# A change to a kernel

A Trainium2 kernel in raw Bass. Each change is traced through the code before it is run; then its result is given, and at the end why.

## The inputs

The reference program's inputs, by name, type and shape:

~~~text
x: float32 [64, 128, 256]
adj: int32 [64, 128, 128]
L0_gnn_attn_w: float32 [3, 512]
L0_gnn_attn_b: float32 [3]
L0_gnn_W1: float32 [3, 256, 1024]
L0_gnn_b1: float32 [3, 1024]
L0_gnn_W2: float32 [3, 1024, 256]
L0_gnn_b2: float32 [3, 256]
L0_gnn_g1: float32 [3, 256]
L0_gnn_beta1: float32 [3, 256]
L0_gnn_g2: float32 [3, 256]
L0_gnn_beta2: float32 [3, 256]
L1_gnn_W: float32 [256, 256]
L1_gnn_a: float32 [512, 1]
L2_gnn_weights: float32 [2, 256, 256]
L2_gnn_bias: float32 [16, 256]
L3_gnn_W: float32 [256, 256]
L3_gnn_b: float32 [256]
L3_gnn_attn: float32 [256, 256]
~~~

## The kernel

This version passes the check below. Parts that the changes do not touch are left out, as marked.

~~~python
import concourse.bass as bass
from concourse import mybir
from contextlib import ExitStack
F32, F16, BF16, I32 = mybir.dt.float32, mybir.dt.float16, mybir.dt.bfloat16, mybir.dt.int32
ALU, ACT, AX = mybir.AluOpType, mybir.ActivationFunctionType, mybir.AxisListType
B, N, D = 64, 128, 256
G = 4
NG = B // G
T = G * N
L = 3
KD = D // 128
H = 4 * D
KH = H // 128
STEPS = L * NG
EPS = 1e-5
SLOPE = 0.2
FAR = 9e15
WS = 64.0
HB = 3
PT_AT = 2
AGG_AT = 6
def first_network(nc, xs, ident, half, bank, x, adj, attn_w, attn_b, w1, b1_down, w2, b2, g1, beta1, g2, beta2, g1_down, beta1_down):
    ctx = ExitStack()
    with ctx:
        def sb(name, shape, dt=F32):
            return ctx.enter_context(nc.sbuf_tensor(name, shape, dt))
        def sem(name):
            return ctx.enter_context(nc.semaphore(name))
# ... lines 29 to 71 left out
        def pair(banks, g):
            return banks[g // 2][:, (g % 2) * D:(g % 2 + 1) * D]
        par_in = sem("par_in")
# ... lines 75 to 117 left out
        def _(eng):
            def load_w(l):
                eng.dma_start(stage[:, 0:2048].rearrange("p (k h) -> p k h", k=KD),
                              w1[l].rearrange("(k p) h -> p k h", p=128)).then_inc(w_in[0], 16)
                eng.dma_start(stage[:, 2048:4096].rearrange("p (k d) -> p k d", k=KH),
                              w2[l].rearrange("(k p) d -> p k d", p=128)).then_inc(w_in[1], 16)
            def load_adj(g, b):
                eng.dma_start(adji[:, b, :, :], adj[g].rearrange("g i j -> i g j")).then_inc(adj_in[b], 16)
            def load_x(g, b):
                eng.dma_start(xs[:, g, :, :], x[g].rearrange("g n d -> n g d")).then_inc(x_in[b], 16)
            load_w(0)
            load_adj(0, 0)
            load_adj(1, 1)
            load_x(0, 0)
            load_x(1, 1)
            for g in range(2, NG):
                eng.wait_ge(adj_used, g - 1)
                load_adj(g, g % 2)
            for l in range(1, L):
                eng.wait_ge(w_used, (KD + 1) * l)
                eng.wait_ge(w_split, (KD + 1) * l)
                eng.wait_ge(shift_ready, l)
                load_w(l)
            for g in range(NG):
                eng.wait_ge(x_in[g % 2], 16 * (g // 2 + 1))
                eng.sem_inc(x_ready, 1)
                if g + 2 < NG:
                    load_x(g + 2, g % 2)
            with eng.Fori(NG, STEPS) as s:
                eng.wait_ge(x_stored, s - (NG - 1))
                eng.sem_inc(x_ready, 1)
        @block.gpsimd
        def _(eng):
            eng.memset(ident[:, :], 0.0).then_inc(init_chain, 1)
            eng.memset(half[:, :], -0.5).then_inc(const_ready, 1)
            eng.wait_ge(init_chain, 1)
            eng.affine_select(out=ident[:, :], in_=ident[:, :], compare_op=ALU.not_equal, fill=1.0,
                              base=0, pattern=[[-1, 128]], channel_multiplier=1).then_inc(const_ready, 1)
            for tile, src in ((aw, attn_w), (g1b, g1), (betab, beta1), (junk_b2, b2), (g2b, g2), (beta2b, beta2)):
                eng.dma_start(tile[:, :, :], src.partition_broadcast(128)).then_inc(par_in, 16)
            eng.dma_start(ab[:, :], attn_b.partition_broadcast(128)).then_inc(par_in, 16)
            for tile, src in ((b1c, b1_down), (g1c, g1_down), (beta1c, beta1_down)):
                eng.dma_start(tile[:, :, :], src).then_inc(par_in, 16)
            eng.wait_ge(par_in, 16 * 10)
            eng.tensor_tensor(out=betab[:, :, :], in0=betab[:, :, :], in1=junk_b2[:, :, :], op=ALU.add)\
               .then_inc(hb_chain, 1)
            def wide(t, l):
                return t[:, l, :].unsqueeze(1).to_broadcast([128, G, D])
            def root(var_ready, rstd_ready, ve, rstd, s):
                eng.wait_ge(var_ready, s + 1)
                eng.tensor_tensor(out=rstd[:, :], in0=ve[:, :], in1=half[:, :], op=ALU.pow).then_inc(rstd_ready, 1)
            def gain1(s, l):
                eng.wait_ge(z_ready, s + 1)
                eng.tensor_tensor(out=hb[:, s & 1, :, :], in0=z[:, :, :], in1=wide(g1b, l), op=ALU.mult)\
                   .then_inc(hb_chain, 1)
                eng.wait_ge(hb_chain, s + 2)
                eng.tensor_tensor(out=hb[:, s & 1, :, :], in0=hb[:, s & 1, :, :], in1=wide(betab, l), op=ALU.add)\
                   .then_inc(hb_ready, 1)
            def gain2(s, slot, l):
                eng.wait_ge(z2_ready, s + 1)
                eng.tensor_tensor(out=xs[:, slot, :, :], in0=z2[:, :, :], in1=wide(g2b, l), op=ALU.mult)\
                   .then_inc(x_chain, 1)
                eng.wait_ge(x_chain, s + 1)
                eng.tensor_tensor(out=xs[:, slot, :, :], in0=xs[:, slot, :, :], in1=wide(beta2b, l), op=ALU.add)\
                   .then_inc(x_stored, 1)
            root(var1_ready, rstd1_ready, ve1, rstd1, 0)
            gain1(0, 0)
            def step(t, first=False, last=False):
                if not first:
                    u = t - 1
                    root(var2_ready, rstd2_ready, ve2, rstd2, u)
                    gain2(u, u & (NG - 1), layer(u))
                if not last:
                    s = t + 1
                    root(var1_ready, rstd1_ready, ve1, rstd1, s)
                    gain1(s, layer(s))
            step(0, first=True)
            with eng.Fori(1, STEPS - 1) as t:
                step(t)
            step(STEPS - 1, last=True)
            root(var2_ready, rstd2_ready, ve2, rstd2, STEPS - 1)
            gain2(STEPS - 1, NG - 1, L - 1)
# ... lines 200 to 210 left out
            def exps(s):
                eng.wait_ge(scores_ready, s + 1)
                for g in range(G):
                    ins = eng.activation(v[:, g, :], v[:, g, :], ACT.Exp, bias=nm[:, g:g + 1],
                                         accum_out=rs[:, g:g + 1])
                ins.then_inc(exp_done, 1)
# ... lines 217 to 253 left out
            def spread(s):
                eng.wait_ge(cols_done, 2 * G * (s + 1))
                for g in range(G):
                    ins = eng.matmul(sp[:, g * N:(g + 1) * N], sij[:, G + g:G + g + 1].to_broadcast([128, 128]),
                                     ident[:, :], start=True, stop=True)
                ins.then_inc(spread_ready, 1)
# ... lines 260 to 264 left out
            def gather(s, slot, first=False):
                eng.wait_ge(pt_copied, s + 1)
                eng.wait_ge(x_ready, s + 1)
                if not first:
                    eng.wait_ge(htl_done, KD * s)
                for g in range(G):
                    eng.matmul(pair(agg, g), pts[:, g, :], xs[:, slot, g, :], start=True, stop=True)\
                       .then_inc(agg_ready, 1)
# ... lines 273 to 321 left out
            def step(t, l, first=False, more=2):
                up(t, l, first, more)
                for g in range(G):
                    down(t, l, g, first)
                    if g == 1 and more >= 2:
                        spread(t + 2)
                    if g == G - 2 and more >= 1:
                        heads(t + 1)
# ... lines 330 to 399 left out
            def moments(zt, st, mv, ve, chain, base, var_ready):
                for g in range(G):
                    eng.wait_ge(chain, base + G + g)
                    eng.bn_stats(st[:, g, :], zt[:, g, :]).then_inc(chain, 1)
                    if g:
                        ins = eng.bn_aggr(mv[:, g - 1, :], st[:, g - 1, :])
                ins.then_inc(chain, 1)
                eng.wait_ge(chain, base + 2 * G + 1)
                eng.tensor_scalar(ve[:, 0:G - 1], mv[:, 0:G - 1, 1], EPS, None, ALU.add)
                eng.bn_aggr(mv[:, G - 1, :], st[:, G - 1, :]).then_inc(chain, 1)
                eng.wait_ge(chain, base + 2 * G + 2)
                eng.tensor_scalar(ve[:, G - 1:G], mv[:, G - 1:G, 1], EPS, None, ALU.add).then_inc(var_ready, 1)
# ... lines 412 to 468 left out
            def step(t, first=False, more=2):
                if not first:
                    residual2(t - 1, 1)
                    norm2(t - 1)
                gelu_low(t, 0)
                gelu_low(t, 1)
                if not first:
                    norm2_end(t - 1)
                for m in range(2, KH):
                    gelu_low(t, m)
                    if m >= KH - 1 - G and m < KH - 1 and more >= 2:
                        cols(t + 2, (t + 2) & (NG - 1), layer(t + 2), [m - (KH - 1 - G)])
                if more >= 1:
                    recip(t + 1)
                    gathered(t + 1, (t + 1) & (NG - 1))
                    norm1(t + 1)
                if more >= 2:
                    scores(t + 2, layer(t + 2))
                if more >= 1:
                    norm1_end(t + 1)
                if more >= 2:
                    scores_end(t + 2, (t + 2) & (NG - 1))
                if more >= 1:
                    head_low(t + 1)
                residual2(t, 0, first)
# ... lines 494 to 501 left out
def wait(eng, sem, value):
    if not isinstance(value, int) or value > 0:
        eng.wait_ge(sem, value)
def other_networks(nc, xs, ident, half, bank, x, adj, w1g, a1g, w2g, bias, w3, b3_down, b3, attn3, out):
    ctx = ExitStack()
    with ctx:
        def sb(name, shape, dt=F32):
            return ctx.enter_context(nc.sbuf_tensor(name, shape, dt))
        sems = {}
        def sem(name):
            sems[name] = ctx.enter_context(nc.semaphore(name))
            return sems[name]
        wf = sb("wf", [128, KD, D])
        ab2 = sb("ab2", [128, 2, D])
        wa = sb("wa", [128, KD, 2])
        wm2 = sb("wm2", [128, 2, KD, D])
        wm = sb("wm", [128, KD, D])
        biasm = sb("biasm", [128, D])
        wb = sb("wb", [128, KD, D])
        wat = sb("wat", [128, KD, D])
        bb = sb("bb", [128, D])
        bc = sb("bc", [128, KD])
        identb = sb("identb", [128, 128], BF16)
        pick = sb("pick", [128, 4, 32], BF16)
        xin = sb("xin", [128, 2, G, D])
        adji = sb("adji2", [128, 2, G, N], I32)
        lab = sb("lab", [128, 4, G, N], BF16)
        r1 = sb("r1", [128, G, D])
        u1 = sb("u1", [128, G, D])
        u1t = sb("u1t", [128, KD, T])
        wh = sb("wh", [128, G, D])
        ec = sb("ec", [128, 2 * G])
# ... lines 534 to 542 left out
        negf = sb("negf", [128, G, D])
        posf = sb("posf", [128, G, D])
        r2 = sb("r2", [128, G, D])
        u2 = sb("u2", [128, G, D])
        u2t = sb("u2t", [128, KD, T])
        labt = sb("labt", [128, T], BF16)
        hot = sb("hot", [128, 16, T], BF16)
        cnt = sb("cnt", [128, T])
        r3 = sb("r3", [128, G, D])
        u3 = sb("u3", [128, G, D])
        u3t = sb("u3t", [128, KD, T])
        hh = sb("hh", [128, G, D])
        hht = sb("hht", [128, KD, T])
        hat = sb("hat", [128, KD, T])
# ... lines 557 to 561 left out
        ptb = sb("ptb", [128, G, N])
        negb = sb("negb", [128, G, D])
        posb = sb("posb", [128, G, D])
        y = sb("y", [128, G, D])
        class Norm:
            def __init__(self, name):
                self.st = sb(name + "_st", [128, G, 6])
                self.mv = sb(name + "_mv", [128, G, 2])
# ... lines 570 to 579 left out
        n1, n2, n3, n4 = Norm("n1"), Norm("n2"), Norm("n3"), Norm("n4")
        fp, fs = bank[0:2], bank[2]
        mp = bank[3:5]
        bp, bs = bank[5:7], bank[7]
        def pair(banks, g):
            return banks[g // 2][:, (g % 2) * D:(g % 2 + 1) * D]
        def flat(t):
            return t[:, :, :].rearrange("p a b -> p (a b)")
        def half_of(t, i):
            return t[:, 2 * i:2 * i + 2, :].rearrange("p g d -> p (g d)")
        par_in = sem("par2_in")
# ... lines 591 to 598 left out
        u1_turned, u1t_done = sem("u1_turned"), sem("u1t_done")
# ... lines 600 to 610 left out
        fneg, fpos, fexpn = sem("fneg"), sem("fpos"), sem("fexpn")
        fsum = sem("fsum")
        u2_raw = sem("u2_raw")
        lab_turned, labt_done = sem("lab_turned"), sem("labt_done")
        hot_ready = sem("hot_ready")
        cnt_ready, cnt_done = sem("cnt_ready"), sem("cnt_done")
        u2_turned, u2t_done = sem("u2_turned"), sem("u2t_done")
        mout = sem("mout")
        r3_ready = sem("r3_ready")
        u3_turned, u3t_done = sem("u3_turned"), sem("u3t_done")
        hht_ready, hht_done = sem("hht_ready"), sem("hht_done")
        hat_ready, hat_done = sem("hat_ready"), sem("hat_done")
        hh_ready, hh_done = sem("hh_ready"), sem("hh_done")
# ... lines 624 to 628 left out
        bturn, bturn_done = sem("bturn"), sem("bturn_done")
        bagg = sem("bagg")
        bneg, bpos, bexpn = sem("bneg"), sem("bpos"), sem("bexpn")
        bsum = sem("bsum")
        y_raw = sem("y_raw")
        out_done = sem("out_done")
        block = ctx.enter_context(nc.Block())
        def steps(eng, step):
            for i in range(-3, 1):
                step(i)
            with eng.Fori(1, NG - 3) as i:
                step(i)
            for i in range(NG - 3, NG + 1):
                step(i)
        def there(s):
            return not isinstance(s, int) or 0 <= s < NG
        @block.sync
        def _(eng):
            for dst, src in (
                (wf[:, :, :], w1g.rearrange("(k p) o -> p k o", p=128)),
                (ab2[:, :, :], a1g.partition_broadcast(128)),
                (wm2[:, :, :, :].rearrange("p w k o -> p (w k) o"), w2g.rearrange("(w k p) o -> p (w k) o", p=128, k=KD)),
                (wb[:, :, :], w3.rearrange("(k p) o -> p k o", p=128)),
                (wat[:, :, :], attn3.rearrange("(k p) o -> p k o", p=128)),
                (bb[:, :], b3.partition_broadcast(128)),
                (bc[:, :], b3_down),
            ):
                eng.dma_start(dst, src).then_inc(par_in, 16)
            eng.wait_ge(const_ready, 1)
            for c in range(4):
                eng.dma_start(biasm[32 * c:32 * c + 4, :], bias[c]).then_inc(par_in, 16)
            def load(s, b):
                eng.dma_start(adji[:, b, :, :], adj[s].rearrange("g i j -> i g j")).then_inc(adj_in[b], 16)
                eng.dma_start(xin[:, b, :, :], x[s].rearrange("g n d -> n g d")).then_inc(x_in[b], 16)
            def store(s):
                eng.wait_ge(n4.done, s + 1)
                eng.dma_start(out[s].rearrange("g n d -> n g d"), y[:, :, :]).then_inc(out_done, 16)
            load(0, 0)
            load(1, 1)
            for s in range(2, 6):
                eng.wait_ge(lab_ready, s - 1)
                eng.wait_ge(r1_ready, s - 1)
                load(s, s % 2)
            with eng.Fori(0, (NG - 6) // 2) as h:
                for b in range(2):
                    eng.wait_ge(lab_ready, 2 * h + 5 + b)
                    eng.wait_ge(r1_ready, 2 * h + 5 + b)
                    load(2 * h + 6 + b, b)
                    store(2 * h + b)
            for s in range(NG - 6, NG):
                store(s)
            eng.wait_ge(out_done, 16 * NG)
        @block.gpsimd
        def _(eng):
            eng.memset(biasm[:, :], 0.0).then_inc(const_ready, 1)
            eng.memset(pick[:, :, :], 0.0).then_inc(pick_chain, 1)
            eng.tensor_copy(identb[:, :], ident[:, :]).then_inc(const_ready, 1)
            eng.wait_ge(pick_chain, 1)
            eng.affine_select(out=pick[:, :, :], in_=pick[:, :, :], compare_op=ALU.not_equal, fill=1.0,
                              base=0, pattern=[[1, 4], [-1, 32]], channel_multiplier=0).then_inc(const_ready, 1)
            def root(n, s, shift=False):
                if there(s):
                    eng.wait_ge(n.var_ready, s + 1)
                    eng.tensor_tensor(out=n.rstd[:, :], in0=n.ve[:, :], in1=half[:, :], op=ALU.pow)\
                       .then_inc(n.rstd_ready, 1)
                    if shift:
                        eng.tensor_scalar(n.drop[:, :], n.mv[:, :, 0], -1.0, None, ALU.mult)\
                           .then_inc(n.drop_ready, 1)
                        eng.wait_ge(n.rstd_ready, s + 1)
                        eng.wait_ge(n.drop_ready, s + 1)
                        eng.tensor_tensor(out=n.shift[:, :], in0=n.drop[:, :], in1=n.rstd[:, :], op=ALU.mult)\
                           .then_inc(n.shift_ready, 1)
            def enter(s, b):
                if there(s):
                    eng.wait_ge(adj_in[b], 16 * (s // 2 + 1) if isinstance(s, int) else ((s >> 1) + 1) * 16)
                    wait(eng, n1.done, s)
                    wait(eng, bscores, s - 3)
                    eng.tensor_copy(lab[:, s & 3, :, :], adji[:, b, :, :]).then_inc(lab_ready, 1)
                    eng.wait_ge(x_in[b], 16 * (s // 2 + 1) if isinstance(s, int) else ((s >> 1) + 1) * 16)
                    eng.tensor_tensor(out=r1[:, :, :], in0=xin[:, b, :, :], in1=xs[:, s, :, :], op=ALU.add)\
                       .then_inc(r1_ready, 1)
            def add_pos(s, total, total_ready, pos, pos_ready, raw):
                if there(s):
                    eng.wait_ge(total_ready, s + 1)
                    eng.wait_ge(pos_ready, s + 1)
                    eng.tensor_tensor(out=total[:, :, :], in0=total[:, :, :], in1=pos[:, :, :], op=ALU.add)\
                       .then_inc(raw, 1)
            def step(i, b):
                add_pos(i - 1, y, bsum, posb, bpos, y_raw)
                root(n2, i + 1)
                enter(i + 3, b)
                root(n1, i + 3, shift=True)
                root(n4, i - 1, shift=True)
                add_pos(i + 2, r2, fsum, posf, fpos, u2_raw)
                root(n3, i + 1)
            for i in range(-3, 1):
                step(i, (i + 3) % 2)
            with eng.Fori(0, (NG - 4) // 2) as h:
                step(2 * h + 1, 0)
                step(2 * h + 2, 1)
            for i in range(NG - 3, NG + 1):
                step(i, 0)
        @block.scalar
        def _(eng):
            eng.wait_ge(par_in, 16 * 11)
            def banks_out(s, banks, ready, dst, done, bias_col=None):
                if there(s):
                    for k in range(2):
                        eng.wait_ge(ready, 2 * s + k + 1)
                        if bias_col is None:
                            eng.activation(dst(k), banks[k][:, :], ACT.Copy).then_inc(done, 1)
                        else:
                            eng.activation(dst(k), banks[k][:, :], ACT.Identity, bias=bias_col[:, k:k + 1])\
                               .then_inc(done, 1)
            def one_out(s, src, ready, dst, done):
                if there(s):
                    eng.wait_ge(ready, s + 1)
                    eng.activation(dst, src, ACT.Copy).then_inc(done, 1)
            def exps(s, vt, nm, rs, scores_ready, done):
                if there(s):
                    eng.wait_ge(scores_ready, s + 1)
                    for g in range(G):
                        ins = eng.activation(vt[:, g, :], vt[:, g, :], ACT.Exp, bias=nm[:, g:g + 1],
                                             accum_out=rs[:, g:g + 1])
                    ins.then_inc(done, 1)
            def elu(s, banks, agg_ready, ri, ri_ready, pos, pos_ready, neg, neg_ready, expn, raw):
                if there(s):
                    eng.wait_ge(ri_ready, s + 1)
                    wait(eng, raw, s)
                    for g in range(G):
                        eng.wait_ge(agg_ready, G * s + g // 2 * 2 + 2)
                        eng.wait_ge(neg_ready, 2 * s + g // 2 + 1)
                        ins = eng.activation(pos[:, g, :], pair(banks, g), ACT.Relu, scale=ri[:, g:g + 1])
                    ins.then_inc(pos_ready, 1)
                    eng.activation(flat(neg), flat(neg), ACT.Exp).then_inc(expn, 1)
            def normed(s, n, src, dst, readers):
                if there(s):
                    eng.wait_ge(n.shift_ready, s + 1)
                    for reader, count in readers:
                        wait(eng, reader, count)
                    for g in range(G):
                        ins = eng.activation(dst[:, g, :], src[:, g, :], ACT.Identity, scale=n.rstd[:, g:g + 1],
                                             bias=n.shift[:, g:g + 1])
                    ins.then_inc(n.done, 1)
            def step(i):
                banks_out(i + 2, fp, u1_turned, lambda k: u1t[:, k, :], u1t_done)
                elu(i - 1, bp, bagg, rib, bri, posb, bpos, negb, bneg, bexpn, y_raw)
                one_out(i + 1, mp[0][:, :].bitcast(BF16)[:, 0:T], lab_turned, labt[:, :], labt_done)
                banks_out(i + 2, fp, wh_ready, lambda k: half_of(wh, k), wh_done)
                one_out(i + 2, fs[:, 0:2 * G], ec_ready, ec[:, :], ec_done)
                banks_out(i, bp, u3_turned, lambda k: u3t[:, k, :], u3t_done)
                exps(i + 2, vf, nmf, rsf, fscores, fexp)
                banks_out(i, bp, hht_ready, lambda k: hht[:, k, :], hht_done, bc)
                one_out(i + 1, mp[1][:, :], cnt_ready, cnt[:, :], cnt_done)
                banks_out(i + 1, mp, u2_turned, lambda k: u2t[:, k, :], u2t_done)
                banks_out(i, bp, hat_ready, lambda k: hat[:, k, :], hat_done)
                normed(i - 1, n4, y, y, [])
                one_out(i + 2, fs[:, :], fturn, flat(ptf), fturn_done)
                exps(i, vb, nmb, rsb, bscores, bexp)
                elu(i + 2, fp, fagg, rif, fri, posf, fpos, negf, fneg, fexpn, u2_raw)
                normed(i + 3, n1, r1, u1, [(fsum, i + 3), (u1_turned, 2 * (i + 3))])
                one_out(i, bs[:, :], bturn, flat(ptb), bturn_done)
            steps(eng, step)
        @block.tensor
        def _(eng):
            eng.wait_ge(par_in, 16 * 11)
            eng.wait_ge(const_ready, 3)
            eng.wait_ge(wa_ready, 5)
            def turn_features(s, src, src_ready, banks, turned, bank_free, free_count):
                if there(s):
                    eng.wait_ge(src_ready, s + 1)
                    wait(eng, bank_free, free_count)
                    for k in range(KD):
                        for g in range(G):
                            ins = eng.transpose(banks[k][:, g * N:(g + 1) * N], src[:, g, k * 128:(k + 1) * 128],
                                                ident[:, :])
                        ins.then_inc(turned, 1)
            def turn_probs(s, src, src_ready, bank_, turned):
                if there(s):
                    eng.wait_ge(src_ready, s + 1)
                    for g in range(G):
                        ins = eng.transpose(bank_[:, g * N:(g + 1) * N], src[:, g, :], ident[:, :])
                    ins.then_inc(turned, 1)
            def turn_labels(s):
                if there(s):
                    eng.wait_ge(lab_ready, s + 1)
                    wait(eng, r3_ready, 2 * s)
                    for g in range(G):
                        ins = eng.transpose(mp[0][:, :].bitcast(BF16)[:, g * N:(g + 1) * N],
                                            lab[:, s & 3, g, :], identb[:, :])
                    ins.then_inc(lab_turned, 1)
            def project(s):
                if there(s):
# ... lines 822 to 825 left out
                                             start=(k == 0), stop=(k == KD - 1))
                        if g % 2:
                            ins.then_inc(wh_ready, 1)
                    wait(eng, fturn_done, s)
                    for g in range(G):
                        for k in range(KD):
                            ins = eng.matmul(fs[:, 2 * g:2 * g + 2], u1t[:, k, g * N:(g + 1) * N], wa[:, k, :],
                                             start=(k == 0), stop=(k == KD - 1))
                    ins.then_inc(ec_ready, 1)
            def spread(s):
                if there(s):
                    eng.wait_ge(ec_done, s + 1)
                    for g in range(G):
                        ins = eng.matmul(fs[:, g * N:(g + 1) * N],
                                         ec[:, 2 * g + 1:2 * g + 2].to_broadcast([128, 128]), ident[:, :],
                                         start=True, stop=True)
                    ins.then_inc(fspread, 1)
            def gather(s, pt, pt_done, feats, feats_done, feats_count, banks, ready):
                if there(s):
                    eng.wait_ge(pt_done, s + 1)
                    eng.wait_ge(feats_done, feats_count)
                    for g in range(G):
                        eng.matmul(pair(banks, g), pt[:, g, :], feats[:, g, :], start=True, stop=True)\
                           .then_inc(ready, 1)
            def count(s):
                if there(s):
                    for q in range(4):
                        eng.wait_ge(hot_ready, 4 * s + q + 1)
                        for c in range(4):
                            ins = eng.matmul(mp[1][32 * c:32 * c + 32, :], pick[:, q, :], hot[:, 4 * q + c, :],
                                             start=(q == 0), stop=(q == 3), tile_position=(0, 32 * c))
                    ins.then_inc(cnt_ready, 1)
            def mid(s):
                if there(s):
                    eng.wait_ge(u2t_done, 2 * s + 2)
                    eng.wait_ge(cnt_done, s + 1)
                    for g in range(G):
                        for k in range(KD):
                            eng.matmul(pair(mp, g), u2t[:, k, g * N:(g + 1) * N], wm[:, k, :],
                                       start=(k == 0), stop=False)
                        ins = eng.matmul(pair(mp, g), cnt[:, g * N:(g + 1) * N], biasm[:, :], start=False, stop=True)
                        if g % 2:
                            ins.then_inc(mout, 1)
            def across(s, w, src, src_done, done):
                if there(s):
                    eng.wait_ge(src_done, 2 * s + 2)
                    for o in range(KD):
                        for k in range(KD):
                            ins = eng.matmul(bp[o][:, :], w[:, k, o * 128:(o + 1) * 128], src[:, k, :],
                                             start=(k == 0), stop=(k == KD - 1))
                        ins.then_inc(done, 1)
            def along(s):
                if there(s):
                    eng.wait_ge(hat_done, 2 * s + 2)
                    for g in range(G):
                        for k in range(KD):
                            ins = eng.matmul(pair(bp, g), u3t[:, k, g * N:(g + 1) * N], wb[:, k, :],
                                             start=(k == 0), stop=(k == KD - 1))
                        if g % 2:
                            ins.then_inc(hh_ready, 1)
            def back_scores(s):
                if there(s):
                    wait(eng, bturn_done, s)
                    for g in range(G):
                        for k in range(KD):
                            ins = eng.matmul(bs[:, g * N:(g + 1) * N], hat[:, k, g * N:(g + 1) * N],
                                             hht[:, k, g * N:(g + 1) * N], start=(k == 0), stop=(k == KD - 1))
                    ins.then_inc(bsc, 1)
            def step(i):
                f, m, b = i + 2, i + 1, i
                turn_features(f, u1, n1.done, fp, u1_turned, fpos, f)
                turn_labels(m)
                project(f)
                turn_features(b, u3, n3.done, bp, u3_turned, bpos, b)
                spread(f)
                across(b, wb, u3t, u3t_done, hht_ready)
                count(m)
                if there(m):
                    eng.wait_ge(labt_done, m + 1)
                    eng.wait_ge(cnt_done, m + 1)
                turn_features(m, u2, n2.done, mp, u2_turned, r3_ready, 2 * m)
                across(b, wat, hht, hht_done, hat_ready)
                along(b)
                back_scores(b)
                turn_probs(f, vf, ftop, fs, fturn)
                gather(f, ptf, fturn_done, wh, wh_done, 2 * f + 2, fp, fagg)
                mid(m)
                turn_probs(b, vb, bexp, bs, bturn)
                gather(b, ptb, bturn_done, hh, hh_done, 2 * b + 2, bp, bagg)
            steps(eng, step)
        @block.vector
        def _(eng):
            eng.wait_ge(par_in, 16 * 11)
            eng.tensor_tensor(out=flat(wm), in0=wm2[:, 0, :, :].rearrange("p k o -> p (k o)"),
                              in1=wm2[:, 1, :, :].rearrange("p k o -> p (k o)"), op=ALU.add).then_inc(wa_ready, 1)
            for k in range(KD):
                for a in range(2):
# ... lines 923 to 925 left out
            eng.wait_ge(wa_ready, 5)
            def moments(s, n, src, ready):
                if there(s):
                    eng.wait_ge(ready, s + 1)
                    base = (G + 2) * s
                    for g in range(G):
                        if g:
                            eng.wait_ge(n.chain, base + g)
                        eng.bn_stats(n.st[:, g, :], src[:, g, :]).then_inc(n.chain, 1)
                        if g:
                            ins = eng.bn_aggr(n.mv[:, g - 1, :], n.st[:, g - 1, :])
                    ins.then_inc(n.chain, 1)
                    eng.wait_ge(n.chain, base + G + 1)
                    eng.tensor_scalar(n.ve[:, 0:G - 1], n.mv[:, 0:G - 1, 1], EPS, None, ALU.add)
                    eng.bn_aggr(n.mv[:, G - 1, :], n.st[:, G - 1, :]).then_inc(n.chain, 1)
                    eng.wait_ge(n.chain, base + G + 2)
                    eng.tensor_scalar(n.ve[:, G - 1:G], n.mv[:, G - 1:G, 1], EPS, None, ALU.add)\
                       .then_inc(n.var_ready, 1)
            def normed(s, n, src, dst, readers=()):
                if there(s):
                    eng.wait_ge(n.rstd_ready, s + 1)
                    for reader, count in readers:
                        wait(eng, reader, count)
                    for g in range(G):
                        ins = eng.tensor_scalar(dst[:, g, :], src[:, g, :], n.mv[:, g, 0:1], n.rstd[:, g:g + 1],
                                                ALU.subtract, ALU.mult)
                    ins.then_inc(n.done, 1)
            def hots(s):
                if there(s):
                    eng.wait_ge(labt_done, s + 1)
                    wait(eng, cnt_ready, s)
                    for l in range(16):
                        ins = eng.tensor_scalar(hot[:, l, :], labt[:, :], float(l), None, ALU.is_equal)
                        if l % 4 == 3:
                            ins.then_inc(hot_ready, 1)
# ... lines 961 to 999 left out
            def negatives(s, banks, agg_ready, ri, ri_ready, neg, neg_ready):
                if there(s):
                    eng.wait_ge(ri_ready, s + 1)
                    for g in range(G):
                        eng.wait_ge(agg_ready, G * s + g // 2 * 2 + 2)
                        ins = eng.tensor_scalar(neg[:, g, :], pair(banks, g), ri[:, g:g + 1], 0.0, ALU.mult, ALU.min)
                        if g % 2:
                            ins.then_inc(neg_ready, 1)
            def less_one(s, neg, expn, base, dst, sum_ready, readers=()):
                if there(s):
                    eng.wait_ge(expn, s + 1)
                    for reader, count in readers:
                        wait(eng, reader, count)
                    eng.scalar_tensor_tensor(out=flat(dst), in0=flat(neg), scalar=-1.0, in1=flat(base),
                                             op0=ALU.add, op1=ALU.add).then_inc(sum_ready, 1)
            def mid_sum(s):
                if there(s):
                    for k in range(2):
                        eng.wait_ge(mout, 2 * s + k + 1)
                        eng.scalar_tensor_tensor(out=half_of(r3, k), in0=half_of(u2, k), scalar=2.0,
                                                 in1=mp[k][:, :], op0=ALU.mult, op1=ALU.add).then_inc(r3_ready, 1)
            def add_bias(s):
                if there(s):
                    for k in range(2):
                        eng.wait_ge(hh_ready, 2 * s + k + 1)
                        eng.tensor_tensor(out=hh[:, 2 * k:2 * k + 2, :],
                                          in0=bp[k][:, :].rearrange("p (g d) -> p g d", g=2),
                                          in1=bb[:, :].unsqueeze(1).to_broadcast([128, 2, D]), op=ALU.add)\
                           .then_inc(hh_done, 1)
            def back_softmax(s):
                if there(s):
                    eng.tensor_scalar(mkb[:, :, :], lab[:, s & 3, :, :], 0.0, -3e38, ALU.is_equal, ALU.mult)\
                       .then_inc(bchain, 1)
                    eng.wait_ge(bchain, 2 * s + 1)
                    wait(eng, bturn, s)
                    eng.wait_ge(bsc, s + 1)
                    eng.tensor_tensor(out=vb[:, :, :], in0=mkb[:, :, :],
                                      in1=bs[:, :].rearrange("p (g n) -> p g n", g=G), op=ALU.add).then_inc(bchain, 1)
                    eng.wait_ge(bchain, 2 * s + 2)
                    eng.tensor_reduce(nmb[:, :], vb[:, :, :], AX.X, ALU.max, negate=True).then_inc(bscores, 1)
            def back_recip(s):
                if there(s):
                    eng.wait_ge(bexp, s + 1)
                    eng.reciprocal(rib[:, :], rsb[:, :]).then_inc(bri, 1)
            def step(i):
                f, m, b = i + 2, i + 1, i
                negatives(b - 1, bp, bagg, rib, bri, negb, bneg)
                less_one(b - 1, negb, bexpn, u3, y, bsum, [(out_done, 16 * (b - 1))])
                normed(b, n3, r3, u3, [(bsum, b), (u3_turned, 2 * b)])
                moments(m, n2, r2, u2_raw)
                front_scores(f)
                normed(m, n2, r2, u2, [(u2_turned, 2 * m)])
                hots(m)
                largest(f)
                moments(f + 1, n1, r1, r1_ready)
                moments(b - 1, n4, y, y_raw)
                add_bias(b)
                back_softmax(b)
                negatives(f, fp, fagg, rif, fri, negf, fneg)
                back_recip(b)
                less_one(f, negf, fexpn, u1, r2, fsum)
                if there(m):
                    mid_sum(m)
                    eng.wait_ge(r3_ready, 2 * m + 2)
                moments(m, n3, r3, n2.done)
            steps(eng, step)
def layer(s):
    return s // NG if isinstance(s, int) else (s >> (NG.bit_length() - 1)).with_bounds(min_val=0, max_val=L - 1)
# ... lines 1068 to 1070 left out
def build(nc, x, adj, first, others, out):
    with (
        nc.sbuf_tensor("xs", [128, NG, G, D], F32) as xs,
        nc.sbuf_tensor("ident", [128, 128], F32) as ident,
        nc.sbuf_tensor("half", [128, G], F32) as half,
        ExitStack() as ctx,
    ):
        bank = [ctx.enter_context(nc.psum_tensor(f"bank{i}", [128, T], F32)) for i in range(8)]
        first_network(nc, xs, ident, half, bank, x, adj, *first)
        other_networks(nc, xs, ident, half, bank, x, adj, *others, out)
def kernel(**inputs):
# ... lines 1082 to 1086 left out
    def give(name, shape=None, order=None, as_name=None):
        a = np.asarray(inputs[name])
        if shape:
            a = a.reshape(shape)
        if order:
            a = a.transpose(order)
        name = "in_" + (as_name or name)
        arrays[name] = np.ascontiguousarray(a)
        return nc.dram_tensor(name, a.shape, mybir.dt.from_np(a.dtype), kind="ExternalInput").ap()
# ... lines 1096 to 1098 left out
    adj = give("adj", (NG, G, N, N))
# ... lines 1100 to 1102 left out
    others = [give("L1_gnn_W"), give("L1_gnn_a", (2, D)),
              give("L2_gnn_weights", (2, D, D), (0, 2, 1)).rearrange("w i o -> (w i) o"),
              give("L2_gnn_bias", (4, 4, D), (1, 0, 2)),
              give("L3_gnn_W", None, (1, 0)), give("L3_gnn_b", (KD, 128), (1, 0), "b3_down"), give("L3_gnn_b"),
              give("L3_gnn_attn")]
    out = nc.dram_tensor("out", (NG, G, N, D), F32, kind="ExternalOutput").ap()
    build(nc, x, adj, first, others, out)
# ... lines 1110 to 1112 left out
~~~

## The check

Each version is built for the chip and then run in the instruction-level simulator with its race detector on. The run must end, and the outputs must be finite and agree with the reference within bounds. A version can fail by a data race, a semaphore race, a deadlock, NaN or inf, wrong values, a read of memory that it has not written, or a refusal by the build. The simulator fills memory that was never written with NaN and refuses most reads of bytes that still belong to an earlier tile.

## Change 1, to the kernel above

~~~diff
--- before.py
+++ after.py
@@ -502,7 +502,7 @@
 def wait(eng, sem, value):
     if not isinstance(value, int) or value > 0:
         eng.wait_ge(sem, value)
-def other_networks(nc, xs, ident, half, bank, x, adj, w1g, a1g, w2g, bias, w3, b3_down, b3, attn3, out):
+def other_networks(nc, xs, ident, half, bank, x, adj, w1g, a1g, w2g, bias, w3, b3_down, attn3, out):
     ctx = ExitStack()
     with ctx:
         def sb(name, shape, dt=F32):
@@ -512,14 +512,11 @@
             sems[name] = ctx.enter_context(nc.semaphore(name))
             return sems[name]
         wf = sb("wf", [128, KD, D])
-        ab2 = sb("ab2", [128, 2, D])
         wa = sb("wa", [128, KD, 2])
-        wm2 = sb("wm2", [128, 2, KD, D])
         wm = sb("wm", [128, KD, D])
         biasm = sb("biasm", [128, D])
         wb = sb("wb", [128, KD, D])
         wat = sb("wat", [128, KD, D])
-        bb = sb("bb", [128, D])
         bc = sb("bc", [128, KD])
         identb = sb("identb", [128, 128], BF16)
         pick = sb("pick", [128, 4, 32], BF16)
@@ -527,7 +524,7 @@
         adji = sb("adji2", [128, 2, G, N], I32)
         lab = sb("lab", [128, 4, G, N], BF16)
         r1 = sb("r1", [128, G, D])
-        u1 = sb("u1", [128, G, D])
+        u1 = [sb(f"u1_{i}", [128, G, D]) for i in range(2)]
         u1t = sb("u1t", [128, KD, T])
         wh = sb("wh", [128, G, D])
         ec = sb("ec", [128, 2 * G])
@@ -549,7 +546,7 @@
         hot = sb("hot", [128, 16, T], BF16)
         cnt = sb("cnt", [128, T])
         r3 = sb("r3", [128, G, D])
-        u3 = sb("u3", [128, G, D])
+        u3 = [sb(f"u3_{i}", [128, G, D]) for i in range(2)]
         u3t = sb("u3t", [128, KD, T])
         hh = sb("hh", [128, G, D])
         hht = sb("hht", [128, KD, T])
@@ -563,6 +560,8 @@
         negb = sb("negb", [128, G, D])
         posb = sb("posb", [128, G, D])
         y = sb("y", [128, G, D])
+        wm2 = y[:, :, :].rearrange("p (w k) o -> p w k o", k=KD)
+        ab2 = negb[:, 0:2, :]
         class Norm:
             def __init__(self, name):
                 self.st = sb(name + "_st", [128, G, 6])
@@ -634,12 +633,13 @@
         out_done = sem("out_done")
         block = ctx.enter_context(nc.Block())
         def steps(eng, step):
-            for i in range(-3, 1):
-                step(i)
-            with eng.Fori(1, NG - 3) as i:
-                step(i)
+            for i in range(-3, 3):
+                step(i, i % 2)
+            with eng.Fori(0, (NG - 6) // 2) as h:
+                step(2 * h + 3, 1)
+                step(2 * h + 4, 0)
             for i in range(NG - 3, NG + 1):
-                step(i)
+                step(i, i % 2)
         def there(s):
             return not isinstance(s, int) or 0 <= s < NG
         @block.sync
@@ -647,10 +647,9 @@
             for dst, src in (
                 (wf[:, :, :], w1g.rearrange("(k p) o -> p k o", p=128)),
                 (ab2[:, :, :], a1g.partition_broadcast(128)),
-                (wm2[:, :, :, :].rearrange("p w k o -> p (w k) o"), w2g.rearrange("(w k p) o -> p (w k) o", p=128, k=KD)),
+                (y[:, :, :], w2g.rearrange("(w k p) o -> p (w k) o", p=128, k=KD)),
                 (wb[:, :, :], w3.rearrange("(k p) o -> p k o", p=128)),
                 (wat[:, :, :], attn3.rearrange("(k p) o -> p k o", p=128)),
-                (bb[:, :], b3.partition_broadcast(128)),
                 (bc[:, :], b3_down),
             ):
                 eng.dma_start(dst, src).then_inc(par_in, 16)
@@ -713,24 +712,18 @@
                     eng.wait_ge(pos_ready, s + 1)
                     eng.tensor_tensor(out=total[:, :, :], in0=total[:, :, :], in1=pos[:, :, :], op=ALU.add)\
                        .then_inc(raw, 1)
-            def step(i, b):
+            def step(i, own):
+                root(n3, i)
                 add_pos(i - 1, y, bsum, posb, bpos, y_raw)
                 root(n2, i + 1)
-                enter(i + 3, b)
+                enter(i + 3, 1 - own)
                 root(n1, i + 3, shift=True)
                 root(n4, i - 1, shift=True)
                 add_pos(i + 2, r2, fsum, posf, fpos, u2_raw)
-                root(n3, i + 1)
-            for i in range(-3, 1):
-                step(i, (i + 3) % 2)
-            with eng.Fori(0, (NG - 4) // 2) as h:
-                step(2 * h + 1, 0)
-                step(2 * h + 2, 1)
-            for i in range(NG - 3, NG + 1):
-                step(i, 0)
+            steps(eng, step)
         @block.scalar
         def _(eng):
-            eng.wait_ge(par_in, 16 * 11)
+            eng.wait_ge(par_in, 16 * 10)
             def banks_out(s, banks, ready, dst, done, bias_col=None):
                 if there(s):
                     for k in range(2):
@@ -770,28 +763,29 @@
                         ins = eng.activation(dst[:, g, :], src[:, g, :], ACT.Identity, scale=n.rstd[:, g:g + 1],
                                              bias=n.shift[:, g:g + 1])
                     ins.then_inc(n.done, 1)
-            def step(i):
+            def step(i, own):
                 banks_out(i + 2, fp, u1_turned, lambda k: u1t[:, k, :], u1t_done)
+                one_out(i + 1, mp[0][:, :].bitcast(BF16)[:, 0:T], lab_turned, labt[:, :], labt_done)
                 elu(i - 1, bp, bagg, rib, bri, posb, bpos, negb, bneg, bexpn, y_raw)
-                one_out(i + 1, mp[0][:, :].bitcast(BF16)[:, 0:T], lab_turned, labt[:, :], labt_done)
                 banks_out(i + 2, fp, wh_ready, lambda k: half_of(wh, k), wh_done)
+                banks_out(i, bp, u3_turned, lambda k: u3t[:, k, :], u3t_done)
                 one_out(i + 2, fs[:, 0:2 * G], ec_ready, ec[:, :], ec_done)
-                banks_out(i, bp, u3_turned, lambda k: u3t[:, k, :], u3t_done)
+                banks_out(i, bp, hht_ready, lambda k: hht[:, k, :], hht_done, bc)
                 exps(i + 2, vf, nmf, rsf, fscores, fexp)
-                banks_out(i, bp, hht_ready, lambda k: hht[:, k, :], hht_done, bc)
                 one_out(i + 1, mp[1][:, :], cnt_ready, cnt[:, :], cnt_done)
+                banks_out(i, bp, hat_ready, lambda k: hat[:, k, :], hat_done)
                 banks_out(i + 1, mp, u2_turned, lambda k: u2t[:, k, :], u2t_done)
-                banks_out(i, bp, hat_ready, lambda k: hat[:, k, :], hat_done)
-                normed(i - 1, n4, y, y, [])
                 one_out(i + 2, fs[:, :], fturn, flat(ptf), fturn_done)
+                banks_out(i, bp, hh_ready, lambda k: half_of(hh, k), hh_done)
                 exps(i, vb, nmb, rsb, bscores, bexp)
                 elu(i + 2, fp, fagg, rif, fri, posf, fpos, negf, fneg, fexpn, u2_raw)
-                normed(i + 3, n1, r1, u1, [(fsum, i + 3), (u1_turned, 2 * (i + 3))])
                 one_out(i, bs[:, :], bturn, flat(ptb), bturn_done)
+                normed(i + 3, n1, r1, u1[1 - own], [(fsum, i + 2), (u1_turned, 2 * (i + 2))])
+                normed(i - 1, n4, y, y, [])
             steps(eng, step)
         @block.tensor
         def _(eng):
-            eng.wait_ge(par_in, 16 * 11)
+            eng.wait_ge(par_in, 16 * 10)
             eng.wait_ge(const_ready, 3)
             eng.wait_ge(wa_ready, 5)
             def turn_features(s, src, src_ready, banks, turned, bank_free, free_count):
@@ -826,6 +820,8 @@
                                              start=(k == 0), stop=(k == KD - 1))
                         if g % 2:
                             ins.then_inc(wh_ready, 1)
+            def score_columns(s):
+                if there(s):
                     wait(eng, fturn_done, s)
                     for g in range(G):
                         for k in range(KD):
@@ -855,67 +851,71 @@
                             ins = eng.matmul(mp[1][32 * c:32 * c + 32, :], pick[:, q, :], hot[:, 4 * q + c, :],
                                              start=(q == 0), stop=(q == 3), tile_position=(0, 32 * c))
                     ins.then_inc(cnt_ready, 1)
-            def mid(s):
+            def mid(s, a):
                 if there(s):
                     eng.wait_ge(u2t_done, 2 * s + 2)
                     eng.wait_ge(cnt_done, s + 1)
-                    for g in range(G):
+                    for g in (2 * a, 2 * a + 1):
                         for k in range(KD):
                             eng.matmul(pair(mp, g), u2t[:, k, g * N:(g + 1) * N], wm[:, k, :],
                                        start=(k == 0), stop=False)
                         ins = eng.matmul(pair(mp, g), cnt[:, g * N:(g + 1) * N], biasm[:, :], start=False, stop=True)
                         if g % 2:
                             ins.then_inc(mout, 1)
-            def across(s, w, src, src_done, done):
+            def across(s, o, w, src, src_done, done):
                 if there(s):
                     eng.wait_ge(src_done, 2 * s + 2)
-                    for o in range(KD):
+                    for k in range(KD):
+                        ins = eng.matmul(bp[o][:, :], w[:, k, o * 128:(o + 1) * 128], src[:, k, :],
+                                         start=(k == 0), stop=(k == KD - 1))
+                    ins.then_inc(done, 1)
+            def turn_back(s):
+                if there(s):
+                    eng.wait_ge(hat_done, 2 * s + 2)
+                    for g in range(G):
                         for k in range(KD):
-                            ins = eng.matmul(bp[o][:, :], w[:, k, o * 128:(o + 1) * 128], src[:, k, :],
-                                             start=(k == 0), stop=(k == KD - 1))
-                        ins.then_inc(done, 1)
-            def along(s):
-                if there(s):
-                    eng.wait_ge(hat_done, 2 * s + 2)
-                    for g in range(G):
-                        for k in range(KD):
-                            ins = eng.matmul(pair(bp, g), u3t[:, k, g * N:(g + 1) * N], wb[:, k, :],
-                                             start=(k == 0), stop=(k == KD - 1))
+                            ins = eng.transpose(pair(bp, g)[:, k * 128:(k + 1) * 128], hht[:, k, g * N:(g + 1) * N],
+                                                ident[:, :])
                         if g % 2:
                             ins.then_inc(hh_ready, 1)
             def back_scores(s):
                 if there(s):
                     wait(eng, bturn_done, s)
+                    eng.wait_ge(hat_done, 2 * s + 2)
                     for g in range(G):
                         for k in range(KD):
                             ins = eng.matmul(bs[:, g * N:(g + 1) * N], hat[:, k, g * N:(g + 1) * N],
                                              hht[:, k, g * N:(g + 1) * N], start=(k == 0), stop=(k == KD - 1))
                     ins.then_inc(bsc, 1)
-            def step(i):
+            def step(i, own):
                 f, m, b = i + 2, i + 1, i
-                turn_features(f, u1, n1.done, fp, u1_turned, fpos, f)
+                turn_features(f, u1[own], n1.done, fp, u1_turned, fpos, f)
+                gather(b - 1, ptb, bturn_done, hh, hh_done, 2 * b, bp, bagg)
                 turn_labels(m)
                 project(f)
-                turn_features(b, u3, n3.done, bp, u3_turned, bpos, b)
+                turn_features(b, u3[own], n3.done, bp, u3_turned, bpos, b)
+                score_columns(f)
+                across(b, 0, wb, u3t, u3t_done, hht_ready)
                 spread(f)
-                across(b, wb, u3t, u3t_done, hht_ready)
+                across(b, 1, wb, u3t, u3t_done, hht_ready)
                 count(m)
+                across(b, 0, wat, hht, hht_done, hat_ready)
+                across(b, 1, wat, hht, hht_done, hat_ready)
                 if there(m):
                     eng.wait_ge(labt_done, m + 1)
                     eng.wait_ge(cnt_done, m + 1)
                 turn_features(m, u2, n2.done, mp, u2_turned, r3_ready, 2 * m)
-                across(b, wat, hht, hht_done, hat_ready)
-                along(b)
                 back_scores(b)
                 turn_probs(f, vf, ftop, fs, fturn)
+                turn_back(b)
                 gather(f, ptf, fturn_done, wh, wh_done, 2 * f + 2, fp, fagg)
-                mid(m)
+                mid(m, 0)
                 turn_probs(b, vb, bexp, bs, bturn)
-                gather(b, ptb, bturn_done, hh, hh_done, 2 * b + 2, bp, bagg)
+                mid(m, 1)
             steps(eng, step)
         @block.vector
         def _(eng):
-            eng.wait_ge(par_in, 16 * 11)
+            eng.wait_ge(par_in, 16 * 10)
             eng.tensor_tensor(out=flat(wm), in0=wm2[:, 0, :, :].rearrange("p k o -> p (k o)"),
                               in1=wm2[:, 1, :, :].rearrange("p k o -> p (k o)"), op=ALU.add).then_inc(wa_ready, 1)
             for k in range(KD):
@@ -1018,14 +1018,6 @@
                         eng.wait_ge(mout, 2 * s + k + 1)
                         eng.scalar_tensor_tensor(out=half_of(r3, k), in0=half_of(u2, k), scalar=2.0,
                                                  in1=mp[k][:, :], op0=ALU.mult, op1=ALU.add).then_inc(r3_ready, 1)
-            def add_bias(s):
-                if there(s):
-                    for k in range(2):
-                        eng.wait_ge(hh_ready, 2 * s + k + 1)
-                        eng.tensor_tensor(out=hh[:, 2 * k:2 * k + 2, :],
-                                          in0=bp[k][:, :].rearrange("p (g d) -> p g d", g=2),
-                                          in1=bb[:, :].unsqueeze(1).to_broadcast([128, 2, D]), op=ALU.add)\
-                           .then_inc(hh_done, 1)
             def back_softmax(s):
                 if there(s):
                     eng.tensor_scalar(mkb[:, :, :], lab[:, s & 3, :, :], 0.0, -3e38, ALU.is_equal, ALU.mult)\
@@ -1041,27 +1033,26 @@
                 if there(s):
                     eng.wait_ge(bexp, s + 1)
                     eng.reciprocal(rib[:, :], rsb[:, :]).then_inc(bri, 1)
-            def step(i):
+            def step(i, own):
                 f, m, b = i + 2, i + 1, i
+                if there(b):
+                    eng.wait_ge(r3_ready, 2 * b + 2)
+                moments(b, n3, r3, n2.done)
                 negatives(b - 1, bp, bagg, rib, bri, negb, bneg)
-                less_one(b - 1, negb, bexpn, u3, y, bsum, [(out_done, 16 * (b - 1))])
-                normed(b, n3, r3, u3, [(bsum, b), (u3_turned, 2 * b)])
+                normed(b, n3, r3, u3[own], [(bsum, b - 1), (u3_turned, 2 * b - 2)])
+                less_one(b - 1, negb, bexpn, u3[1 - own], y, bsum, [(out_done, 16 * (b - 1))])
+                hots(m)
                 moments(m, n2, r2, u2_raw)
                 front_scores(f)
-                normed(m, n2, r2, u2, [(u2_turned, 2 * m)])
-                hots(m)
+                normed(m, n2, r2, u2, [(r3_ready, 2 * m), (u2_turned, 2 * m)])
                 largest(f)
+                back_softmax(b)
                 moments(f + 1, n1, r1, r1_ready)
-                moments(b - 1, n4, y, y_raw)
-                add_bias(b)
-                back_softmax(b)
                 negatives(f, fp, fagg, rif, fri, negf, fneg)
                 back_recip(b)
-                less_one(f, negf, fexpn, u1, r2, fsum)
-                if there(m):
-                    mid_sum(m)
-                    eng.wait_ge(r3_ready, 2 * m + 2)
-                moments(m, n3, r3, n2.done)
+                less_one(f, negf, fexpn, u1[own], r2, fsum, [(n2.done, f)])
+                moments(b - 1, n4, y, y_raw)
+                mid_sum(m)
             steps(eng, step)
 def layer(s):
     return s // NG if isinstance(s, int) else (s >> (NG.bit_length() - 1)).with_bounds(min_val=0, max_val=L - 1)
@@ -1103,7 +1094,7 @@
     others = [give("L1_gnn_W"), give("L1_gnn_a", (2, D)),
               give("L2_gnn_weights", (2, D, D), (0, 2, 1)).rearrange("w i o -> (w i) o"),
               give("L2_gnn_bias", (4, 4, D), (1, 0, 2)),
-              give("L3_gnn_W", None, (1, 0)), give("L3_gnn_b", (KD, 128), (1, 0), "b3_down"), give("L3_gnn_b"),
+              give("L3_gnn_W", None, (1, 0)), give("L3_gnn_b", (KD, 128), (1, 0), "b3_down"),
               give("L3_gnn_attn")]
     out = nc.dram_tensor("out", (NG, G, N, D), F32, kind="ExternalOutput").ap()
     build(nc, x, adj, first, others, out)
~~~

### Trace

1. The hunks, in order.
   - Signature: `b3` goes. `ab2`, `wm2`, `bb` lose their tensors.
   - `u1` and `u3` become lists of two. `wm2` becomes a view of `y`, `ab2` of `negb[:, 0:2, :]`.
   - `steps` passes a parity `own`. Sync: the `bb` load goes and w2g goes to `y`. `par_in` waits become `16 * 10`.
   - gpsimd: `root(n3, i)` moves to the front, and the shared `steps` is used.
   - scalar: reordered, a new `banks_out(... hh_ready ... hh_done)`, `normed` n1 with counts one step older.
   - tensor: `score_columns` split off, `across` per bank, `mid` per half, `turn_back` replaces `along`, `gather(b - 1)` moves to the next step.
   - vector: `add_bias` goes, calls are reordered, `moments(n3)` moves to the next step. `kernel` drops an operand.

2. Loop and parity. `range(-3, 3)` gives own 1,0,1,0,1,0. With NG = 16 the Fori has h = 0..4: steps 3..12, own 1 then 0. The tail is 13..16. Every i occurs once, with own = i mod 2. In the Fori f+1 reaches 15, so there is no invalid index. `enter(i + 3, 1 - own)`: at i=-3, s=0, b=0; at i=3, s=6, b=0. That matches `load(s, s % 2)`. At i=13, s=16 and `there` skips it.

3. Parameter loads. Six DMAs plus four for `biasm` make 10 × 16 = 160, the new wait. `y` is [128,4,256], so `(w k)` with k=2 gives the old `wm2` shape. Could a working write hit `y` or `negb` before the weights are read? The first such writes are `negatives(0)` and `less_one(0)` at vector step 1, and vector passes `eng.wait_ge(wa_ready, 5)` first. Scalar's `flat(neg)` waits for `bri`, which comes later. Lines 923-925 are left out; they are taken only as what raises `wa_ready` to 5.

4. Is the new `hh` the same value? `hht` leaves scalar as wb-projected `u3t` plus `bc[:, k]`, features on partitions. `turn_back` writes `pair(bp, g)[:, k * 128:(k + 1) * 128]` from `hht[:, k, g * N:(g + 1) * N]`: nodes on partitions, feature k*128+p in the columns. That equals u3·W + b, with the bias already inside. Operands and `ident` are fp32 in SBUF and the output is fp32 PSUM, which is legal. `ACT.Copy` moves 512 columns per bank to `half_of(hh, k)`.

5. Bank `bp`, in tensor order at step i=5. `gather(4)` waits `hh_done` 10, so scalar has read `turn_back(4)`. `turn_features(5)` waits `bpos` 5: `elu(4)` has read, and it waited `bneg`, so vector has finished too. The Trainium skill's PSUM page makes any two engines on one bank and quadrant an error, reads included; `eng.wait_ge(neg_ready, 2 * s + g // 2 + 1)` keeps the two readers apart. `across(5, o, wb)` waits `u3t_done` 12, the wat pair waits `hht_done` 12, `turn_back` waits `hat_done` 12. Each overwrite follows its readers.

6. Banks `mp` and `fs`. `turn_labels(6)` waits `r3_ready` 12, so both halves of `mid_sum(5)` have read; `count(6)` follows it on the queue. `turn_features(6, u2)` waits `labt_done` and `cnt_done`. `mid(m, 0)` and `mid(m, 1)` each run two finished groups in one bank and give one `mout`: values 13, 14 for m=6, as `mid_sum` expects. `start` on the second g clears only bits, after the first group is complete. `score_columns` keeps `fturn_done`; part of `project` is left out, so its u1t wait is unseen.

7. Two `u1` slots. At step 5 scalar writes sample 8 to slot 0, over sample 6. Its waits are `fsum` 7 and `u1_turned` 14: exactly the `less_one(6)` and turning of sample 6 from step 4. Tensor reads `u1[own]` for f=7, slot 1; vector likewise. No slot is one step short.

8. Two `u3` slots. `normed(5)` writes slot 1 over sample 3, waiting `bsum` 4 and `u3_turned` 8: both finish sample 3. `less_one(4)` then reads slot 0. Its writer is an earlier vector instruction; does anything order the two? The VectorE page warns that a same-engine read after write needs a wait. `bexpn` closes it: it follows `bagg`, which follows `turn_features(4)`, which waited `n3.done`.

9. Other buffers at the longer distance. `ptb` and `hh` are now read by `gather(b - 1)` a step later. Scalar rewrites them after `elu(b - 1)`, which waited for all four `bagg`. `hht` and `hat`: scalar waited `hh_ready` of the previous `turn_back`, after all their readers, and the TensorE page states that matmuls complete in program order. `u2` waits `r3_ready` 2m and `u2_turned` 2m. `r2` is rewritten after `n2.done` f, reached by `normed(m)` in the same step. `y` waits `out_done`. `rib` is rewritten after `bexp`, which follows `elu(b - 1)` on scalar.

10. Deadlock, middle step.
   - Vector starts on `r3_ready` and `n2.done`, both from its own step i-1. gpsimd's first call then gives n3's root.
   - Tensor's `gather(b - 1)` needs scalar's step i-1, then feeds `negatives`, `elu`, `less_one`, `add_pos`.
   - `turn_features(b)` needs `n3.done` (before `less_one`) and `bpos`. Scalar's u3t copy, then `ec`, then `spread`, `across(b, 1)` and the hht copy run in matching order.
   - `exps(f)` needs the front scores, then `cnt`, then `hat`. Tensor needs `cnt_done` before `turn_features(m)` and `hat_done` after it; scalar gives both before its u2t copy.
   - `back_softmax(b)` needs `bsc`, after `n2.done` from an earlier vector call. Scalar's `hh` copy precedes `exps(b)`.
   - `negatives(f)` precedes `back_recip`, while scalar has `exps(b)` before `elu(f)`: neither needs the other's later call.
   - `mid(m, 1)` follows `bexp`, and `mid_sum` is vector's last call.

   `front_scores` and `largest` are left out. On the printed waits no cycle appears.

11. Ends. At i=-3 only `enter(0)`, n1's moments, root and `normed` run, and negative counts are skipped by `wait`. At i=16, `gather(15)` waits `hh_done` 32 and `bturn_done` 16, both reached at step 15. `elu`, `add_pos`, n4 and `store(15)` follow.

12. Space. Two extra 4 KiB slots against 2 + 4 + 1 KiB removed: 1 KiB of growth. Lines 534-542 and 557-561 are left out, so the total cannot be formed.

13. Weighing. No printed line gives a fault. The riskiest new access is the overwrite of a `u1` or `u3` slot with counts one step older; `[(bsum, b - 1), (u3_turned, 2 * b - 2)]` and its `u1` twin close it. What remains is the unseen space total and the left-out front-score code. The version is expected to pass.

Verdict before the run: it passes the check (chance of passing: 86 in 100).

### Result

The version passed the check.

## Why change 1 passed

A near version failed with a data race:

~~~text
RaceCondition: Single-core race (core 0)
READ(hat) without proper synchronization with prior op WRITE(hat) which is Activation instruction #1175, but this READ is only synchronized with Activation instructions through #1174.
Prior Instruction I-2906 : ACT Activation wait:S[hat_ready]>=1 out=[dt.float32@hat_set:[[1024, 128], [1, 512]]] in=[dt.float32@bank5_set:[[512, 128], [1, 512]], 0, 1, 0] func=ActivationFunctionType.Copy  update:S[hat_done]++1
[cut]
~~~

From that version to this one:

~~~diff
--- before.py
+++ after.py
@@ -882,4 +882,5 @@
                 if there(s):
                     wait(eng, bturn_done, s)
+                    eng.wait_ge(hat_done, 2 * s + 2)
                     for g in range(G):
                         for k in range(KD):
~~~

The easiest place to break was the removal of `along(b)`. In the kernel before the change it stood directly before `back_scores(b)`, and its `eng.wait_ge(hat_done, 2 * s + 2)` also covered that function's reads of `hat`. Its replacement, `turn_back(b)`, carries the same wait but is issued after `back_scores(b)`. Matmul order on the tensor queue does not show that scalar has finished copying the bank into `hat`. The added wait inside `back_scores` restores the order.

The near version lacks only that line. Its message names the write: an Activation copy from `bank5_set` into `hat_set`, waiting `S[hat_ready]>=1`, which is sample 0, k = 0. The reader is not named; it is likely the first `back_scores` matmul reading `hat[:, k, ...]`. Its synchronisation stops at #1174, and the write is #1175. That fits the code. The latest scalar result tensor had waited for is likely the `cnt` copy, through `eng.wait_ge(cnt_done, m + 1)`, and on scalar that copy comes immediately before the `hat` copies.

The deciding rule is shown by the code and the message: with no barrier between, a cross-engine reader needs a wait, its own or through other engines, that covers the last write of what it reads. For sample 0 that is `hat_done` 2, one increment per bank.

On a chip. No chip run of this version is shown, and a pass in the simulator leaves that open.

The trace in hindsight. The forecast was right. The deciding hazard was touched only in step 10: "Tensor needs `cnt_done` before `turn_features(m)` and `hat_done` after it". That is true, because `back_scores` now waits there, but the trace used it for deadlock. Step 5 quoted `hat_done` 12 for `turn_back`, and step 9 treated only the overwrite of `hat`. The first read of `hat` was never closed with its own line, nor was the wait lost with `along` listed. The u1 and u3 slot counts ranked riskiest recount correctly. Steps 3, 6, 10 and 12 left doubts on hidden lines; the passing run settles space and the front-score order for the checker.

To carry over. When a function that waits for another engine's result is removed or moved later on its queue, list every later reader on that queue that relied on the wait, and check that each still has one covering the last write of what it reads.
